# A change to a kernel

A Trainium2 kernel in Tile. Each change is traced through the code before it is run; then its result is given, and at the end why.

## The inputs

From the reference program:

~~~python
kernel_name = 'mk_prb_d1_jaxref_r4_6e888b'
~~~

The reference program's inputs, by name, type and shape:

~~~text
L0_attn_x: float32 [8, 1024, 256]
L0_attn_Wq: float32 [256, 256]
L0_attn_bq: float32 [256]
L0_attn_Wk: float32 [256, 256]
L0_attn_bk: float32 [256]
L0_attn_Wv: float32 [256, 256]
L0_attn_bv: float32 [256]
L0_attn_Wo: float32 [256, 256]
L0_attn_bo: float32 [256]
L0_ffn_Wg: float32 [256, 8]
L0_ffn_W1: float32 [8, 256, 352]
L0_ffn_W2: float32 [8, 256, 352]
L0_ffn_W3: float32 [8, 352, 256]
L0_ffn_Ws1: float32 [256, 704]
L0_ffn_Ws2: float32 [256, 704]
L0_ffn_Ws3: float32 [704, 256]
~~~

## The kernel

This version passes the check below. Parts that the changes do not touch are left out, as marked.

~~~python
from contextlib import ExitStack, nullcontext
import concourse.bass as bass
import concourse.tile as tile
from concourse import mybir
from concourse.masks import make_identity
from concourse._compat import with_exitstack
F32 = mybir.dt.float32
F32R = mybir.dt.float32r
I32 = mybir.dt.int32
U32 = mybir.dt.uint32
AF = mybir.ActivationFunctionType
ALU = mybir.AluOpType
AX = mybir.AxisListType
PSUM = bass.MemoryType.PSUM
DRAM = bass.MemoryType.DRAM
D = 256
H = 16
HD = 16
S = 1024
E = 8
HID = 352
# ... lines 22 to 31 stand in the diff
    nc = tc.nc
    NB = x.shape[0]
    NT = NB * S
    T = NT // 128
    NG = 2 * NT // GRP + E - 1
    def f32(a):
        return a.bitcast(F32) if a.dtype == F32R else a
    def dma(out, in_):
        return nc.sync.dma_start(out=f32(out), in_=f32(in_))
    const = ctx.enter_context(tc.tile_pool(name="const", bufs=1))
    sb = ctx.enter_context(tc.tile_pool(name="sb", bufs=2))
    ps = ctx.enter_context(tc.tile_pool(name="ps", bufs=2, space=PSUM))
# ... lines 44 to 50 stand in the diff
    xtd = [dr.tile([128, 2, 2, S], F32R, name=f"xtd{b}") for b in range(NB)]
    xsd = dr.tile([NG * GRP, D], F32, name="xsd")
    yd = dr.tile([NG * GRP, D], F32, name="yd")
    ident = const.tile([128, 128], F32, name="ident")
    make_identity(nc, ident)
    bqk = const.tile([128, 2, 2], F32, name="bqk")
    dma(out=bqk[:, 0, :], in_=bq.rearrange("(c p) -> p c", p=128))
    dma(out=bqk[:, 1, :], in_=bk.rearrange("(c p) -> p c", p=128))
    bvb = const.tile([128, D], F32, name="bvb")
    dma(out=bvb, in_=bv.partition_broadcast(128))
    bob = sb.tile([128, D], F32, tag="tanh", bufs=2, name="bob")
    dma(out=bob, in_=bo.partition_broadcast(128))
    def split(hi, lo, src):
# ... lines 64 to 74 stand in the diff
        dma(out=wqkv[i], in_=wt)
    wo = const.tile([128, 2, 4, D], F32R, name="wo")
    wos = sb.tile([128, 4, D], F32, tag="nat", bufs=2, name="wos")
    nc.vector.memset(wos, 0.0)
    for j in range(4):
        dma(out=wos[32 * j:32 * j + HD],
                          in_=Wo.rearrange("(g j d) n -> j d g n", j=4, d=HD)[j])
    split(wo[:, 0], wo[:, 1], wos)
    qst = [const.tile([128, S], F32R, name=f"qst{i}") for i in range(NSLOT)]
    kst = [const.tile([128, S], F32R, name=f"kst{i}") for i in range(NSLOT)]
    slope = const.tile([1, 2 * H], F32, name="slope")
    sl = const.tile([1, H], F32, name="sl")
    for h in range(H):
        nc.vector.memset(sl[:, h:h + 1], 1.0 / 2.0 ** (h / H))
    sl2 = slope.rearrange("o (h t) -> o h t", t=2)
    shi = const.tile([1, H], F32R, name="shi")
    nc.scalar.copy(shi, sl)
    nc.vector.tensor_copy(sl2[:, :, 0], shi.bitcast(F32))
    nc.vector.tensor_tensor(sl2[:, :, 1], sl, shi.bitcast(F32), ALU.subtract)
    qext = dr.tile([2 * H, S], F32R, name="qext")
    qes = sb.tile([2 * H, S], F32R, tag="nat", bufs=2, name="qes")
    onerow = sb.tile([1, 512], F32, tag="t", bufs=3, name="onerow")
    nc.vector.memset(onerow, 1.0)
    for hf in range(2):
        p = gen_bank([2 * H, 512], "slp")
        nc.tensor.matmul(p, slope, onerow, start=True, stop=True)
        nc.scalar.copy(qes[:, hf * 512:(hf + 1) * 512], p)
    dma(out=qext[:, :], in_=qes)
    posi = sb.tile([1, S], I32, tag="nat", bufs=2, name="posi")
    nc.gpsimd.iota(posi, pattern=[[1, S]], base=1 - S, channel_multiplier=0)
    pos = sb.tile([1, 2, S], F32R, tag="nat", bufs=2, name="pos")
    nc.vector.tensor_copy(pos[:, 0], posi)
    nc.vector.memset(pos[:, 1].bitcast(F32), 1.0)
    for i in range(NSLOT):
        for j in range(2):
            r = 64 * j + 48
            for e in range(4):
                dma(out=kst[i][r + e:r + e + 1], in_=pos[:, e // 2])
    vt = [const.tile([128, 8, H, HD + 1], F32, name=f"vt{i}") for i in range(2)]
    for v in vt:
        nc.gpsimd.memset(v[:, :, :, HD], 1.0)
    logits = const.tile([128, T, E], F32, name="logits")
    slots = const.tile([128, 2, T], U32, name="slots")
    prob = const.tile([128, 2, T], F32, name="prob")
    gexp = const.tile([1, NG], I32, name="gexp")
    def transpose_split(src, name):
        xt = sb.tile([128, 2, 2, GRP], F32R, tag="xT", bufs=3, name=name)
        p = gen_bank([128, 2, GRP], "tp")
        for c in range(2):
            for k in range(2):
                nc.tensor.transpose(p[:, c, k * 128:(k + 1) * 128],
                                    src[:, k, c * 128:(c + 1) * 128], ident)
# ... lines 127 to 165 stand in the diff
                    for (pa, pb) in PARTS:
                        nc.tensor.matmul(p, wg[:, pa, c], xtt[:, pb, c], start=n == 0, stop=n == 5)
# ... lines 168 to 228 stand in the diff
    def load_slot(t):
        if t >= 8 * NB:
            return
        b, s = divmod(t, 8)
        m, s = divmod(s, 4)
        for qk, dst in ((0, qst[t % NSLOT]), (1, kst[t % NSLOT])):
            nat = nats[b, m, qk]
            for j in range(2):
                h = 2 * s + j
                for r, part in enumerate((0, 1, 0) if qk == 0 else (0, 0, 1)):
                    r0 = 64 * j + HD * r
                    dma(out=dst[r0:r0 + HD], in_=nat[HD * h:HD * h + HD, part])
                if qk == 0:
                    hh = 8 * m + h
# ... lines 243 to 260 stand in the diff
        nc.scalar.copy(hl[:, 0], p)
        nc.vector.tensor_tensor(hl[:, 1], p, hl[:, 0].bitcast(F32), ALU.subtract)
        md = dr.tile([2, 32, 128], F32R, tag="md", bufs=2, name="md")
        dma(out=md.rearrange("r q t -> q r t"), in_=hl)
# ... lines 265 to 354 stand in the diff
        buf = [bt[:, i].rearrange("p (t e) -> p t e", e=E) for bt in big for i in range(3)]
        L = logits
        smt = sb.tile([128, 4, T], F32, tag="t", bufs=3, name="smt")
        sm = [smt[:, i] for i in range(4)]
        m1, m2, i1, r1 = sm
        ei = sb.tile([128, E], I32, tag="rei", bufs=1, name="ei")
        nc.gpsimd.iota(ei, pattern=[[1, E]], base=0, channel_multiplier=0)
        ef = sb.tile([128, E], F32, tag="ref", bufs=1, name="ef")
        nc.vector.tensor_copy(ef, ei)
        em = sb.tile([128, E], F32, tag="rem", bufs=1, name="em")
        nc.vector.tensor_scalar(em, ef, -float(E), None, ALU.add)
        def eb(t):
            return t.unsqueeze(1).to_broadcast([128, T, E])
        def tb(t):
            return t.unsqueeze(2).to_broadcast([128, T, E])
        oh1, oh2, L2, w, cum, u = buf
        def argtop(src, m, oh):
            nc.vector.tensor_reduce(m, src, AX.X, ALU.max)
            nc.vector.tensor_tensor(w, src, tb(m), ALU.is_equal)
            nc.vector.tensor_tensor(w, w, eb(em), ALU.mult)
            nc.vector.tensor_reduce(i1, w, AX.X, ALU.min)
            nc.vector.tensor_tensor(oh, eb(em), tb(i1), ALU.is_equal)
        argtop(L, m1, oh1)
        nc.vector.scalar_tensor_tensor(L2, oh1, -3.0e38, L, ALU.mult, ALU.add)
        argtop(L2, m2, oh2)
        nc.vector.tensor_tensor(m2, m2, m1, ALU.subtract)
        nc.scalar.activation(m2, m2, AF.Exp)
        nc.vector.tensor_scalar(m1, m2, 1.0, None, ALU.add)
        nc.vector.reciprocal(prob[:, 0], m1)
        nc.vector.tensor_tensor(prob[:, 1], m2, prob[:, 0], ALU.mult)
        nc.vector.tensor_tensor(w, oh1, oh2, ALU.add)
        upper = sb.tile([128, 128], F32, tag="h1", bufs=3, name="upper")
        nc.gpsimd.memset(upper, 1.0)
        nc.gpsimd.affine_select(out=upper, in_=upper, pattern=[[1, 128]], compare_op=ALU.is_gt,
                                fill=0.0, base=0, channel_multiplier=-1)
        ones = sb.tile([128, 128], F32, tag="h1", bufs=3, name="ones")
# ... lines 391 to 397 left out
        step = 1
        while step < T:
# ... lines 400 to 402 left out
            step *= 2
        cnt = sb.tile([128, E], I32, tag="rc", bufs=1, name="cnt")
        nc.vector.tensor_scalar(cnt, a[:, T - 1], float(GRP - 1), None, ALU.add)
        nc.vector.tensor_scalar(cnt, cnt, ~(GRP - 1), None, ALU.bitwise_and)
        end = sb.tile([128, 2, E], F32, tag="rend", bufs=1, name="end")
        pad = sb.tile([128, E], F32, tag="rpad", bufs=1, name="pad")
        nc.vector.tensor_copy(pad, cnt)
        nc.vector.tensor_copy(end[:, 0], pad)
        ea, eo = end[:, 0], end[:, 1]
        for step in (1, 2, 4):
            nc.vector.tensor_copy(eo[:, 0:step], ea[:, 0:step])
            nc.vector.tensor_tensor(eo[:, step:], ea[:, step:], ea[:, :E - step], ALU.add)
            ea, eo = eo, ea
        nc.vector.tensor_tensor(eo, ea, pad, ALU.subtract)
        nc.vector.tensor_tensor(c, a, tot.rearrange("p (t e) -> p t e", e=E), ALU.subtract)
        nc.vector.tensor_tensor(c, c, pre.rearrange("p (t e) -> p t e", e=E), ALU.add)
        nc.vector.tensor_tensor(c, c, eb(eo), ALU.add)
        for i, oh in enumerate((oh1, oh2)):
            nc.vector.tensor_tensor(w, c, oh, ALU.mult)
            nc.vector.tensor_reduce(r1, w, AX.X, ALU.add)
            nc.vector.tensor_copy(slots[:, i], r1)
        gi = sb.tile([1, NG], I32, tag="rgi", bufs=1, name="gi")
        nc.gpsimd.iota(gi, pattern=[[GRP, NG]], base=0, channel_multiplier=0)
        gf = sb.tile([1, NG], F32, tag="rgf", bufs=1, name="gf")
        nc.vector.tensor_copy(gf, gi)
        ge = sb.tile([1, NG, E], F32, tag="oh", bufs=1, name="ge")
        nc.vector.tensor_tensor(ge, gf.unsqueeze(2).to_broadcast([1, NG, E]),
                                ea[0:1].unsqueeze(1).to_broadcast([1, NG, E]), ALU.is_ge)
        nc.vector.tensor_reduce(gf, ge, AX.X, ALU.add)
# ... lines 432 to 603 stand in the diff
        'L0_ffn_W3', 'L0_ffn_Ws1', 'L0_ffn_Ws2', 'L0_ffn_Ws3']
def kernel(**inputs):
    import numpy as _np
    import concourse.bacc as _bacc
    import concourse.tile as _tile
    from concourse import mybir as _mybir
    from concourse.bass_utils import run_bass_kernel_spmd as _run
    nc = _bacc.Bacc("TRN2", target_bir_lowering=False, num_devices=1)
    arrays, args = {}, []
    for name in _INS:
        a = _np.ascontiguousarray(inputs[name])
        arrays[f"in_{name}_dram"] = a
        args.append(nc.dram_tensor(f"in_{name}_dram", a.shape, _mybir.dt.from_np(a.dtype), kind="ExternalInput").ap())
    args.append(nc.dram_tensor("out_0_dram", inputs['L0_attn_x'].shape, F32, kind="ExternalOutput").ap())
# ... lines 618 to 621 left out
~~~

## The check

Each version is built for the chip and then run in the instruction-level simulator with its race detector on. The run must end, and the outputs must be finite and agree with the reference within bounds. A version can fail by a data race, a semaphore race, a deadlock, NaN or inf, wrong values, a read of memory that it has not written, or a refusal by the build. The simulator fills memory that was never written with NaN and refuses most reads of bytes that still belong to an earlier tile. Tile gives a tile its slot at its first write; tiles of one tag take their slots in the order in which the code first writes them, while other ready work may be reordered; a deadlock over slots is found when the kernel is built.

## Change 1, to the kernel above

~~~diff
--- before.py
+++ after.py
@@ -22,10 +22,12 @@
 GRP = 256
 EPS = 1e-5
 BLK = ((0, 128), (128, 128), (256, 96))
-W1O, W2O, W3O, WCOLS = 0, 2 * HID, 4 * HID, 4 * HID + 3 * D
+W1O, W2O, W3O = 0, 2 * HID, 4 * HID
 PARTS = ((0, 0), (1, 0), (0, 1))
 KROWS = 50
 NSLOT = 5
+XSB = 3
+EB = 6
 @with_exitstack
 def block_kernel(ctx: ExitStack, tc, x, Wq, bq, Wk, bk, Wv, bv, Wo, bo,
                  Wg, W1, W2, W3, Ws1, Ws2, Ws3, out):
@@ -44,7 +46,8 @@
     dr = ctx.enter_context(tc.tile_pool(name="dr", bufs=1, space=DRAM))
     def gen_bank(shape, name):
         return ps.tile(shape, F32, tag="gen", bufs=3, name=name)
-    wd = dr.tile([E + 2, 128, 2 * WCOLS], F32R, name="wd")
+    w12d = dr.tile([E + 2, 128, 2 * W3O], F32R, name="w12d")
+    w3d = dr.tile([E + 2, 128, 6 * D], F32R, name="w3d")
     wqkv = dr.tile([3, 128, 2, 2, D], F32R, name="wqkv")
     base = [dr.tile([128, 8, D], F32, name=f"base{b}") for b in range(NB)]
     xhd = [dr.tile([128, 8, D], F32, name=f"xhd{b}") for b in range(NB)]
@@ -64,11 +67,11 @@
         nc.scalar.copy(hi, src)
         nc.vector.tensor_tensor(lo, src, hi.bitcast(F32), ALU.subtract)
     wg = const.tile([128, 2, 2, E], F32R, name="wg")
-    st = sb.tile([128, 2, E], F32, tag="xs", bufs=3, name="wgs")
+    st = sb.tile([128, 2, E], F32, tag="xs", bufs=XSB, name="wgs")
     dma(out=st, in_=Wg.rearrange("(c p) e -> p c e", p=128))
     split(wg[:, 0], wg[:, 1], st)
     for i, w in enumerate((Wq, Wk, Wv)):
-        st = sb.tile([128, 2, D], F32, tag="xs", bufs=3, name="wst")
+        st = sb.tile([128, 2, D], F32, tag="xs", bufs=XSB, name="wst")
         dma(out=st, in_=w.rearrange("(c p) n -> p c n", p=128))
         wt = sb.tile([128, 2, 2, D], F32R, tag="xT", bufs=3, name="wt")
         split(wt[:, 0], wt[:, 1], st)
@@ -127,39 +130,51 @@
         nc.scalar.copy(xt[:, 0], p)
         nc.vector.tensor_tensor(xt[:, 1], p, xt[:, 0].bitcast(F32), ALU.subtract)
         return xt
-    def norm(b):
+    def ln_half(b, q):
         xb = x[b].rearrange("(t p) d -> p t d", p=128)
-        for q in range(2):
-            nt = sb.tile([128, 2, 4, D], F32, tag="wb", bufs=2, name="ln")
-            xt, xh = nt[:, 0], nt[:, 1]
-            dma(out=xt, in_=xb[:, 4 * q:4 * q + 4])
-            stats = sb.tile([128, 4, 6], F32, tag="lns", bufs=2, name="stats")
-            mv = sb.tile([128, 4, 2], F32, tag="lnm", bufs=2, name="mv")
-            for k in range(4):
-                nc.vector.bn_stats(stats[:, k], xt[:, k])
-                nc.vector.bn_aggr(mv[:, k], stats[:, k])
-            ve = sb.tile([128, 4], F32, tag="ln1", bufs=2, name="ve")
-            nc.vector.tensor_scalar(ve, mv[:, :, 1], EPS, None, ALU.add)
-            sd = sb.tile([128, 4], F32, tag="ln2", bufs=2, name="sd")
-            nc.scalar.activation(sd, ve, AF.Sqrt)
-            r = sb.tile([128, 4], F32, tag="ln3", bufs=2, name="r")
-            nc.vector.reciprocal(r, sd)
-            w = sb.tile([128, 4], F32, tag="ln4", bufs=2, name="w")
-            nc.vector.tensor_tensor(w, r, r, ALU.mult)
-            nc.vector.tensor_tensor(w, w, ve, ALU.mult)
-            nc.vector.tensor_scalar(w, w, -0.5, 1.5, ALU.mult, ALU.add)
-            nc.vector.tensor_tensor(r, r, w, ALU.mult)
-            for k in range(4):
-                nc.vector.tensor_scalar(xh[:, k], xt[:, k], mv[:, k, 0:1], r[:, k:k + 1],
-                                        ALU.subtract, ALU.mult)
-            nc.gpsimd.tensor_tensor(xt, xt, bob.unsqueeze(1).to_broadcast([128, 4, D]), ALU.add)
-            dma(out=base[b][:, 4 * q:4 * q + 4], in_=xt)
-            dma(out=xhd[b][:, 4 * q:4 * q + 4], in_=xh)
-            for k in range(2):
-                u = 2 * q + k
-                xtt = transpose_split(xh[:, 2 * k:2 * k + 2], "xtt")
+        nt = sb.tile([128, 2, 4, D], F32, tag="w12", bufs=2, name="ln")
+        xt, xh = nt[:, 0], nt[:, 1]
+        dma(out=xt, in_=xb[:, 4 * q:4 * q + 4])
+        stats = sb.tile([128, 4, 6], F32, tag="lns", bufs=2, name="stats")
+        mv = sb.tile([128, 4, 2], F32, tag="lnm", bufs=2, name="mv")
+        for k in range(4):
+            nc.vector.bn_stats(stats[:, k], xt[:, k])
+            nc.vector.bn_aggr(mv[:, k], stats[:, k])
+        ve = sb.tile([128, 4], F32, tag="ln1", bufs=2, name="ve")
+        nc.vector.tensor_scalar(ve, mv[:, :, 1], EPS, None, ALU.add)
+        sd = sb.tile([128, 4], F32, tag="ln2", bufs=2, name="sd")
+        nc.scalar.activation(sd, ve, AF.Sqrt)
+        r = sb.tile([128, 4], F32, tag="ln3", bufs=2, name="r")
+        nc.vector.reciprocal(r, sd)
+        w = sb.tile([128, 4], F32, tag="ln4", bufs=2, name="w")
+        nc.vector.tensor_tensor(w, r, r, ALU.mult)
+        nc.vector.tensor_tensor(w, w, ve, ALU.mult)
+        nc.vector.tensor_scalar(w, w, -0.5, 1.5, ALU.mult, ALU.add)
+        nc.vector.tensor_tensor(r, r, w, ALU.mult)
+        for k in range(4):
+            nc.vector.tensor_scalar(xh[:, k], xt[:, k], mv[:, k, 0:1], r[:, k:k + 1],
+                                    ALU.subtract, ALU.mult)
+        nc.gpsimd.tensor_tensor(xt, xt, bob.unsqueeze(1).to_broadcast([128, 4, D]), ALU.add)
+        dma(out=base[b][:, 4 * q:4 * q + 4], in_=xt)
+        dma(out=xhd[b][:, 4 * q:4 * q + 4], in_=xh)
+        return xh
+    def norm(batches):
+        p1 = p2 = None
+        todo = [(b, u) for b in batches for u in range(4)] + [None, None]
+        xh = None
+        for it in todo:
+            n1 = n2 = None
+            if it is not None:
+                b, u = it
+                if u % 2 == 0:
+                    xh = ln_half(b, u // 2)
+                    yield 1
+                xtt = transpose_split(xh[:, 2 * (u % 2):2 * (u % 2) + 2], "xtt")
                 dma(out=xtd[b][:, :, :, u * GRP:(u + 1) * GRP], in_=xtt)
-                yield 900
+                n1 = (xtt, 8 * b + 2 * u)
+                yield 860
+            if p1 is not None:
+                xtt, t0 = p1
                 p = gen_bank([E, GRP], "lgp")
                 n = 0
                 for c in range(2):
@@ -168,61 +183,62 @@
                         n += 1
                 lg = sb.tile([E, GRP], F32, tag="h1", bufs=3, name="lg")
                 nc.scalar.copy(lg, p)
-                p2 = gen_bank([128, 2, E], "lgt")
+                n2 = (lg, t0)
+                yield 700
+            if p2 is not None:
+                lg, t0 = p2
+                p = gen_bank([128, 2, E], "lgt")
                 for m in range(2):
-                    nc.tensor.transpose(p2[:, m], lg[:, m * 128:(m + 1) * 128], ident[:E, :E])
-                t0 = b * 8 + 2 * u
-                nc.vector.tensor_copy(logits[:, t0:t0 + 2], p2)
-                yield 900
+                    nc.tensor.transpose(p[:, m], lg[:, m * 128:(m + 1) * 128], ident[:E, :E])
+                nc.vector.tensor_copy(logits[:, t0:t0 + 2], p)
+                yield 120
+            p1, p2 = n1, n2
     nats = {}
     def project(b, m):
-        xh = []
         for hf in range(2):
-            t = sb.tile([128, 2, 2, 512], F32R, tag="xTb", bufs=2, name="xtb")
-            dma(out=t, in_=xtd[b][:, :, :, hf * 512:(hf + 1) * 512])
-            xh.append(t)
-        for qk in range(2):
-            w = sb.tile([128, 2, 2, 128], F32R, tag="xs", bufs=3, name="wqk")
-            dma(out=w, in_=wqkv[qk][:, :, :, m * 128:(m + 1) * 128])
-            nat = sb.tile([128, 2, S], F32R, tag="nat", bufs=2, name="nat")
-            for hf in range(2):
+            xh = sb.tile([128, 2, 2, 512], F32R, tag="xTb", bufs=1, name="xtb")
+            dma(out=xh, in_=xtd[b][:, :, :, hf * 512:(hf + 1) * 512])
+            hs = slice(hf * 512, (hf + 1) * 512)
+            for qk in range(2):
+                if hf == 0:
+                    nats[b, m, qk] = sb.tile([128, 2, S], F32R, tag="nat", bufs=2, name="nat")
+                nat = nats[b, m, qk]
+                w = sb.tile([128, 2, 2, 128], F32R, tag="xs", bufs=XSB, name="wqk")
+                dma(out=w, in_=wqkv[qk][:, :, :, m * 128:(m + 1) * 128])
                 p = gen_bank([128, 512], "qp")
                 n = 0
                 for c in range(2):
                     for (pa, pb) in PARTS:
-                        nc.tensor.matmul(p, w[:, pa, c], xh[hf][:, pb, c],
-                                         start=n == 0, stop=n == 5)
+                        nc.tensor.matmul(p, w[:, pa, c], xh[:, pb, c], start=n == 0, stop=n == 5)
                         n += 1
                 t = sb.tile([128, 512], F32, tag="t", bufs=3, name="qf")
                 nc.vector.tensor_scalar(t, p, bqk[:, qk, m:m + 1],
                                         HD ** -0.5 if qk == 0 else 1.0, ALU.add, ALU.mult)
-                hs = slice(hf * 512, (hf + 1) * 512)
                 nc.scalar.copy(nat[:, 0, hs], t)
                 nc.gpsimd.tensor_tensor(nat[:, 1, hs], t, nat[:, 0, hs].bitcast(F32),
                                         ALU.subtract)
-            yield 2600
-            nats[b, m, qk] = nat
-        load_slot(8 * b + 4 * m)
-        if m == 0:
+                yield 1310
+            if m == 1:
+                continue
             wv = sb.tile([128, 2, 2, D], F32R, tag="xT", bufs=3, name="wvt")
             dma(out=wv, in_=wqkv[2])
             v = vt[b % 2]
-            for kp in range(4):
+            for kp in range(2):
                 p = gen_bank([128, 2, D], "vp")
                 for k in range(2):
                     kb = 2 * kp + k
-                    xx = xh[kb // 4]
                     n = 0
                     for c in range(2):
                         for (pa, pb) in PARTS:
-                            nc.tensor.matmul(
-                                p[:, k], xx[:, pa, c, (kb % 4) * 128:(kb % 4 + 1) * 128],
-                                wv[:, pb, c], start=n == 0, stop=n == 5)
+                            nc.tensor.matmul(p[:, k], xh[:, pa, c, kb * 128:(kb + 1) * 128],
+                                             wv[:, pb, c], start=n == 0, stop=n == 5)
                             n += 1
+                k0 = 4 * hf + 2 * kp
                 nc.vector.tensor_tensor(
-                    v[:, 2 * kp:2 * kp + 2, :, 0:HD], p.rearrange("p k (h d) -> p k h d", d=HD),
+                    v[:, k0:k0 + 2, :, 0:HD], p.rearrange("p k (h d) -> p k h d", d=HD),
                     bvb.rearrange("p (h d) -> p h d", d=HD).unsqueeze(1).to_broadcast([128, 2, H, HD]),
                     ALU.add)
+            yield 2620
     def stack(b, g, h):
         i = (8 * b + 2 * g + h // 2) % NSLOT
         return qst[i], kst[i], 64 * (h % 2)
@@ -243,18 +259,21 @@
                     dma(out=dst[64 * j + 48:64 * j + 50], in_=qext[2 * hh:2 * hh + 2])
     def rowmax(b, g):
         mx = sb.tile([128, 2, 4, 8], F32, tag="mx", bufs=2, name="mx")
-        for h in range(4):
-            q, k, r0 = stack(b, g, h)
+        for s in range(2):
             for qb in range(8):
                 for hf in range(2):
-                    p = ps.tile([128, 512], F32, tag="mx", bufs=2, name="mxp")
-                    nc.tensor.matmul(p, q[r0:r0 + KROWS, qb * 128:(qb + 1) * 128],
-                                     k[r0:r0 + KROWS, hf * 512:(hf + 1) * 512],
-                                     start=True, stop=True)
-                    nc.vector.tensor_reduce(mx[:, hf, h, qb:qb + 1], p, AX.X, ALU.max, negate=True)
-                    yield 1
+                    for h in (2 * s, 2 * s + 1):
+                        q, k, r0 = stack(b, g, h)
+                        p = ps.tile([128, 512], F32, tag="mx", bufs=2, name="mxp")
+                        nc.tensor.matmul(p, q[r0:r0 + KROWS, qb * 128:(qb + 1) * 128],
+                                         k[r0:r0 + KROWS, hf * 512:(hf + 1) * 512],
+                                         start=True, stop=True)
+                        nc.vector.tensor_reduce(mx[:, hf, h, qb:qb + 1], p, AX.X, ALU.max,
+                                                negate=True)
+                    yield 432
         nm = sb.tile([128, 32], F32, tag="nm", bufs=2, name="nm")
         nc.vector.tensor_tensor(nm.rearrange("p (h q) -> p h q", q=8), mx[:, 0], mx[:, 1], ALU.min)
+        yield 0
         p = gen_bank([32, 128], "nmt")
         nc.tensor.transpose(p, nm, ident)
         hl = sb.tile([32, 2, 128], F32R, tag="nmr", bufs=2, name="nmr")
@@ -265,90 +284,90 @@
         for h in range(4):
             q, k, r0 = stack(b, g, h)
             dma(out=q[r0 + 50:r0 + 52], in_=md[:, 8 * h:8 * h + 8].rearrange("r q t -> r (q t)"))
+        yield 210
     acc_of = {}
     o = ps.tile([128, 512], F32, tag="pv", bufs=1, name="o")
     nc.vector.memset(o, 0.0)
-    def attend(b, g):
-        v = vt[b % 2]
+    on = const.tile([128, 16, 32], F32, name="on")
+    nc.gpsimd.memset(on, 0.0)
+    def scores(b, g, qh, kb, h):
+        q, k, r0 = stack(b, g, h)
+        p = ps.tile([128, 512], F32, tag="st", bufs=2, name="st")
+        nc.tensor.matmul(p, k[r0:r0 + KROWS + 2, kb * 128:(kb + 1) * 128],
+                         q[r0:r0 + KROWS + 2, qh * 512:(qh + 1) * 512],
+                         start=True, stop=True)
+        e = sb.tile([128, 512], F32, tag="e", bufs=EB, name="e")
+        nc.scalar.activation(e, p, AF.Exp)
+        return e
+    def values(b, g, qh, kb, es):
+        for h in range(4):
+            nc.tensor.matmul(o[32 * h:32 * h + HD + 1], vt[b % 2][:, kb, 4 * g + h], es[h],
+                             start=kb == 0, stop=kb == 7, tile_position=(0, 32 * h))
+    def normalize(b, g, qh):
+        ot = sb.tile([128, 16, 32], F32, tag="t", bufs=3, name="ot")
+        nc.vector.transpose(ot.rearrange("p k t -> p (k t)"), o)
+        rc = sb.tile([128, 16], F32, tag="rc16", bufs=2, name="rcp")
+        nc.vector.reciprocal(rc, ot[:, :, HD])
+        nc.vector.tensor_tensor(on[:, :, 0:HD], ot[:, :, 0:HD],
+                                rc.unsqueeze(2).to_broadcast([128, 16, HD]), ALU.mult)
+        on2 = sb.tile([128, 512], F32, tag="t", bufs=3, name="on2")
+        nc.vector.transpose(on2, on.rearrange("p k t -> p (k t)"))
+        oh = sb.tile([128, 2, 512], F32R, tag="oh", bufs=1, name="oh")
+        nc.scalar.copy(oh[:, 0], on2)
+        nc.gpsimd.tensor_tensor(oh[:, 1], on2, oh[:, 0].bitcast(F32), ALU.subtract)
+        return oh
+    def outproj(b, g, qh, oh, tp):
+        if g == 0 and tp == 0:
+            acc_of[b, qh] = sb.tile([128, 4, D], F32, tag="acc", bufs=2, name="acc")
+        a = acc_of[b, qh]
+        p = gen_bank([128, 2, D], "op")
+        for k in range(2):
+            t0 = (2 * tp + k) * 128
+            for n, (pa, pb) in enumerate(PARTS):
+                nc.tensor.matmul(p[:, k], oh[:, pa, t0:t0 + 128], wo[:, pb, g],
+                                 start=n == 0, stop=n == 2)
+        at = a[:, 2 * tp:2 * tp + 2]
         if g == 0:
-            for qh in range(2):
-                acc_of[b, qh] = sb.tile([128, 4, D], F32, tag="acc", bufs=2, name="acc")
-        for qh in range(2):
-            def pv(kb, es):
-                for h in range(4):
-                    hh = 4 * g + h
-                    nc.tensor.matmul(o[32 * h:32 * h + HD + 1], v[:, kb, hh], es[h],
-                                     start=kb == 0, stop=kb == 7, tile_position=(0, 32 * h))
-            prev = None
-            for kb in range(8):
-                es = []
-                for h in range(4):
-                    q, k, r0 = stack(b, g, h)
-                    p = ps.tile([128, 512], F32, tag="st", bufs=2, name="st")
-                    nc.tensor.matmul(p, k[r0:r0 + KROWS + 2, kb * 128:(kb + 1) * 128],
-                                     q[r0:r0 + KROWS + 2, qh * 512:(qh + 1) * 512],
-                                     start=True, stop=True)
-                    e = sb.tile([128, 512], F32, tag="e", bufs=5, name="e")
-                    nc.scalar.activation(e, p, AF.Exp)
-                    es.append(e)
-                    if h == 1 and prev is not None:
-                        pv(kb - 1, prev)
-                prev = es
-                yield
-            pv(7, prev)
-            dn = sb.tile([128, 512], F32, tag="t", bufs=3, name="dn")
-            nc.vector.stream_shuffle(dn, o, [16] * 32)
-            nc.vector.reciprocal(dn, dn)
-            on = sb.tile([128, 512], F32, tag="t", bufs=3, name="on")
-            nc.vector.tensor_tensor(on, o, dn, ALU.mult)
-            oh = sb.tile([128, 2, 512], F32R, tag="oh", bufs=1, name="oh")
-            nc.scalar.copy(oh[:, 0], on)
-            nc.gpsimd.tensor_tensor(oh[:, 1], on, oh[:, 0].bitcast(F32), ALU.subtract)
-            a = acc_of[b, qh]
-            for tp in range(2):
-                p = gen_bank([128, 2, D], "op")
-                for k in range(2):
-                    t0 = (2 * tp + k) * 128
-                    for n, (pa, pb) in enumerate(PARTS):
-                        nc.tensor.matmul(p[:, k], oh[:, pa, t0:t0 + 128], wo[:, pb, g],
-                                         start=n == 0, stop=n == 2)
-                at = a[:, 2 * tp:2 * tp + 2]
-                if g == 0:
-                    nc.vector.tensor_copy(at, p)
-                    continue
-                nc.vector.tensor_tensor(at, at, p, ALU.add)
-                if g == 3:
-                    t0 = 4 * qh + 2 * tp
-                    bs = sb.tile([128, 2, D], F32, tag="xs", bufs=3, name="bsa")
-                    dma(out=bs, in_=base[b][:, t0:t0 + 2])
-                    nc.gpsimd.tensor_tensor(bs, bs, at, ALU.add)
-                    dma(out=target(b, t0)[:, t0:t0 + 2], in_=bs)
-    half_done = set()
+            nc.vector.tensor_copy(at, p)
+            return
+        nc.vector.tensor_tensor(at, at, p, ALU.add)
+        if g == 3:
+            t0 = 4 * qh + 2 * tp
+            bs = sb.tile([128, 2, D], F32, tag="xs", bufs=XSB, name="bsa")
+            dma(out=bs, in_=base[b][:, t0:t0 + 2])
+            nc.gpsimd.tensor_tensor(bs, bs, at, ALU.add)
+            dma(out=target(b, t0)[:, t0:t0 + 2], in_=bs)
+    parts_left = {}
     def target(b, t0):
-        if (b, t0) in half_done:
-            return outv[b]
-        half_done.add((b, t0))
-        return base[b]
+        n = parts_left.setdefault((b, t0), 3) - 1
+        parts_left[b, t0] = n
+        return base[b] if n else outv[b]
     outv = [out[b].rearrange("(t p) d -> p t d", p=128) for b in range(NB)]
+    def w12_tile(name):
+        return sb.tile([128, 2, W3O], F32R, tag="w12", bufs=2, name=name)
+    def w3_tile(name):
+        return sb.tile([128, 2, 3 * D], F32R, tag="w3", bufs=2, name=name)
+    def flat(t):
+        return t.rearrange("p t n -> p (t n)")
     def prep(e):
         if e < E:
             srcs = (W1[e], W2[e], W3[e])
         else:
-            o = (e - E) * HID
-            srcs = (Ws1[:, o:o + HID], Ws2[:, o:o + HID], Ws3[o:o + HID])
-        wb = sb.tile([128, 2, WCOLS], F32R, tag="wb", bufs=2, name="wbp")
-        for o, w in ((W1O, srcs[0]), (W2O, srcs[1])):
+            c0 = (e - E) * HID
+            srcs = (Ws1[:, c0:c0 + HID], Ws2[:, c0:c0 + HID], Ws3[c0:c0 + HID])
+        wb = w12_tile("w12p")
+        for c0, w in ((W1O, srcs[0]), (W2O, srcs[1])):
             st = sb.tile([128, 2, HID], F32, tag="hhl", bufs=2, name="wst")
             dma(out=st, in_=w.rearrange("(c p) n -> p c n", p=128))
-            st = st.rearrange("p c n -> p (c n)")
-            split(wb[:, 0, o:o + 2 * HID], wb[:, 1, o:o + 2 * HID], st)
+            split(wb[:, 0, c0:c0 + 2 * HID], wb[:, 1, c0:c0 + 2 * HID], flat(st))
+        dma(out=w12d[e], in_=flat(wb))
+        wb = w3_tile("w3p")
         st = sb.tile([128, 3, D], F32, tag="hhl", bufs=2, name="wst3")
         nc.gpsimd.memset(st[96:128, 2], 0.0)
         dma(out=st[:, 0:2], in_=srcs[2][0:256].rearrange("(c p) n -> p c n", p=128))
         dma(out=st[0:96, 2], in_=srcs[2][256:HID])
-        st = st.rearrange("p c n -> p (c n)")
-        split(wb[:, 0, W3O:], wb[:, 1, W3O:], st)
-        dma(out=wd[e], in_=wb.rearrange("p t n -> p (t n)"))
+        split(wb[:, 0], wb[:, 1], flat(st))
+        dma(out=w3d[e], in_=flat(wb))
     def route():
         n = T * E
         big = [sb.tile([128, 3, n], F32, tag="hhl", bufs=2, name=f"rt{i}") for i in range(2)]
@@ -432,172 +451,307 @@
         nc.vector.tensor_scalar(gf, gf, float(E - 1), None, ALU.min)
         nc.vector.tensor_copy(gexp, gf)
     def scatter():
-        for t in range(T):
-            xr = sb.tile([128, D], F32, tag="h1", bufs=3, name="xr")
-            dma(out=xr, in_=xhd[t // 8][:, t % 8])
-            for i in range(2):
-                ins = nc.gpsimd.indirect_dma_start(
-                    out=xsd[:, :],
-                    out_offset=bass.IndirectOffsetOnAxis(ap=slots[:, i, t:t + 1], axis=0),
-                    in_=xr, in_offset=None)
-                if t or i:
-                    tc.declare_no_dep(ins.ins, group="scatter", reason="each slot is one token's")
-                tc.add_to_no_dep_group("scatter", ins.ins)
-            if t % 4 == 3:
-                yield 1
-    def hidden(xt, wb, hh):
-        for n, (o, m) in enumerate(BLK):
-            p = gen_bank([128, 2, GRP], "ab")
-            for i, wo_ in enumerate((W1O, W2O)):
-                k = 0
-                for c in range(2):
-                    for (pa, pb) in PARTS:
-                        w0 = wo_ + c * HID + o
-                        nc.tensor.matmul(p[:m, i], wb[:, pa, w0:w0 + m], xt[:, pb, c],
-                                         start=k == 0, stop=k == 5)
-                        k += 1
-            t = sb.tile([128, GRP], F32, tag="tanh", bufs=2, name="th")
-            nc.scalar.activation(t[:m], p[:m, 0], AF.Tanh, scale=0.5)
-            nc.vector.scalar_tensor_tensor(t[:m], t[:m], 1.0, p[:m, 0], ALU.add, ALU.mult)
-            h = sb.tile([128, GRP], F32, tag="h1", bufs=3, name="h")
-            nc.vector.scalar_tensor_tensor(h[:m], t[:m], 0.5, p[:m, 1], ALU.mult, ALU.mult)
-            nc.scalar.copy(hh[:m, 0, n], h[:m])
-            nc.gpsimd.tensor_tensor(hh[:m, 1, n], h[:m], hh[:m, 0, n].bitcast(F32), ALU.subtract)
-            yield 1300
-    def down(p, hh, wb, first, last):
-        for k in range(2):
-            for n, (o, m) in enumerate(BLK):
-                for i, (pa, pb) in enumerate(PARTS):
-                    w0 = W3O + n * D
-                    nc.tensor.matmul(p[:, k], hh[:m, pa, n, k * 128:(k + 1) * 128],
-                                     wb[:m, pb, w0:w0 + D],
-                                     start=first and k == 0 and n == 0 and i == 0,
-                                     stop=last and k == 1 and n == 2 and i == 2)
-            yield 1000
+        for t in range(0, T, 2):
+            xr = sb.tile([128, 2, D], F32, tag=f"gy{t // 2 % 2}", bufs=1, name="xr")
+            dma(out=xr, in_=xhd[t // 8][:, t % 8:t % 8 + 2])
+            for k in range(2):
+                for i in range(2):
+                    ins = nc.gpsimd.indirect_dma_start(
+                        out=xsd[:, :],
+                        out_offset=bass.IndirectOffsetOnAxis(ap=slots[:, i, t + k:t + k + 1], axis=0),
+                        in_=xr[:, k], in_offset=None)
+                    if t or k or i:
+                        tc.declare_no_dep(ins.ins, group="scatter", reason="each slot is one token's")
+                    tc.add_to_no_dep_group("scatter", ins.ins)
+            yield
+    def hidden(xt, w, hh, n):
+        c0, m = BLK[n]
+        p = gen_bank([128, 2, GRP], "ab")
+        for i, wo_ in enumerate((W1O, W2O)):
+            k = 0
+            for c in range(2):
+                for (pa, pb) in PARTS:
+                    w0 = wo_ + c * HID + c0
+                    nc.tensor.matmul(p[:m, i], w[:, pa, w0:w0 + m], xt[:, pb, c],
+                                     start=k == 0, stop=k == 5)
+                    k += 1
+        t = sb.tile([128, GRP], F32, tag="tanh", bufs=2, name="th")
+        nc.scalar.activation(t[:m], p[:m, 0], AF.Tanh, scale=0.5)
+        nc.vector.scalar_tensor_tensor(t[:m], t[:m], 1.0, p[:m, 0], ALU.add, ALU.mult)
+        h = sb.tile([128, GRP], F32, tag="h1", bufs=3, name="h")
+        nc.vector.scalar_tensor_tensor(h[:m], t[:m], 0.5, p[:m, 1], ALU.mult, ALU.mult)
+        nc.scalar.copy(hh[:m, 0, n], h[:m])
+        nc.gpsimd.tensor_tensor(hh[:m, 1, n], h[:m], hh[:m, 0, n].bitcast(F32), ALU.subtract)
+        return 1310
+    def hh_tile():
+        return sb.tile([128, 2, 3, GRP], F32R, tag="hhl", bufs=2, name="hh")
+    def down(p, hh, w, k, first, last):
+        for n, (c0, m) in enumerate(BLK):
+            for i, (pa, pb) in enumerate(PARTS):
+                nc.tensor.matmul(p[:, k], hh[:m, pa, n, k * 128:(k + 1) * 128],
+                                 w[:m, pb, n * D:(n + 1) * D],
+                                 start=first and k == 0 and n == 0 and i == 0,
+                                 stop=last and k == 1 and n == 2 and i == 2)
+        return 980
     def experts():
         last = []
-        def load(g):
-            wb = sb.tile([128, 2, WCOLS], F32R, tag="wb", bufs=2, name="wb")
+        w12, w3, xs, xts, hhs = {}, {}, {}, {}, {}
+        def load(g, dst, src, t):
+            if g >= NG:
+                return
             with tc.issue_after(last[0]) if last else nullcontext():
                 e = nc.sync.value_load(gexp[0:1, g:g + 1], min_val=0, max_val=E - 1)
-                last[:] = [dma(out=wb.rearrange("p t n -> p (t n)"),
-                               in_=wd[bass.ds(e, 1)].rearrange("o p n -> (o p) n")).ins]
-            xs = sb.tile([128, 2, D], F32, tag="xs", bufs=3, name="xs")
-            dma(out=xs, in_=xsd[g * GRP:(g + 1) * GRP].rearrange("(k p) d -> p k d", p=128))
-            return wb, xs
-        def up(g, wb, xs):
-            xt = transpose_split(xs, "xt")
-            yield 900
-            hh = sb.tile([128, 2, 3, GRP], F32R, tag="hhl", bufs=2, name="hh")
-            yield from hidden(xt, wb, hh)
-            return hh
-        def fin(g, wb, hh):
+                last[:] = [dma(out=flat(t), in_=src[bass.ds(e, 1)].rearrange("o p n -> (o p) n")).ins]
+            dst[g] = t
+        def load_x(g):
+            if g < NG:
+                xs[g] = sb.tile([128, 2, D], F32, tag="xs", bufs=XSB, name="xs")
+                dma(out=xs[g], in_=xsd[g * GRP:(g + 1) * GRP].rearrange("(k p) d -> p k d", p=128))
+        def down_out(g):
             p = gen_bank([128, 2, D], "yp")
-            yield from down(p, hh, wb, True, True)
-            y = sb.tile([128, 2, D], F32, tag="xs", bufs=3, name="y")
+            for k in range(2):
+                yield down(p, hhs[g], w3[g], k, True, True)
+            y = sb.tile([128, 2, D], F32, tag="xs", bufs=XSB, name="y")
             nc.scalar.copy(y, p)
             dma(out=yd[g * GRP:(g + 1) * GRP].rearrange("(k p) d -> p k d", p=128), in_=y)
+        for g in range(2):
+            load_x(g)
+            load(g, w12, w12d, w12_tile("w12"))
+            load(g, w3, w3d, w3_tile("w3"))
+        xts[0] = transpose_split(xs[0], "xt")
+        yield 860
         for g in range(NG):
-            wb, xs = load(g)
-            hh = yield from up(g, wb, xs)
-            yield from fin(g, wb, hh)
-    shared_w = []
-    def shared(b):
-        if not shared_w:
-            for e in (E, E + 1):
-                wb = sb.tile([128, 2, WCOLS], F32R, tag="wb", bufs=2, name="wbs")
-                dma(out=wb.rearrange("p t n -> p (t n)"), in_=wd[e])
-                shared_w.append(wb)
-        for u in range(4):
-            xt = sb.tile([128, 2, 2, GRP], F32R, tag="xT", bufs=3, name="xtu")
-            dma(out=xt, in_=xtd[b][:, :, :, u * GRP:(u + 1) * GRP])
-            gy = []
-            for i in range(2):
-                gt = sb.tile([128, 2, D], F32, tag=f"gy{i}", bufs=1, name="gt")
-                for k in range(2):
-                    t = b * 8 + 2 * u + k
-                    nc.gpsimd.indirect_dma_start(
-                        out=gt[:, k], out_offset=None, in_=yd[:, :],
-                        in_offset=bass.IndirectOffsetOnAxis(ap=slots[:, i, t:t + 1], axis=0))
-                gy.append(gt)
-            p = None
-            for i in range(2):
-                hh = sb.tile([128, 2, 3, GRP], F32R, tag="hhl", bufs=2, name="hhs")
-                yield from hidden(xt, shared_w[i], hh)
-                if p is None:
-                    p = gen_bank([128, 2, D], "ysp")
-                yield from down(p, hh, shared_w[i], i == 0, i == 1)
-            bs = sb.tile([128, 2, D], F32, tag="xs", bufs=3, name="bs")
-            dma(out=bs, in_=base[b][:, 2 * u:2 * u + 2])
-            nc.vector.tensor_tensor(bs, bs, p, ALU.add)
+            hhs[g] = hh_tile()
+            yield hidden(xts[g], w12[g], hhs[g], 0)
+            if g > 0:
+                yield from down_out(g - 1)
+                if g + 1 < NG:
+                    load(g + 1, w3, w3d, w3_tile("w3"))
+            load_x(g + 2)
+            if g + 1 < NG:
+                xts[g + 1] = transpose_split(xs[g + 1], "xt")
+                yield 860
+            yield hidden(xts[g], w12[g], hhs[g], 1)
+            yield hidden(xts[g], w12[g], hhs[g], 2)
+            if g + 2 < NG:
+                load(g + 2, w12, w12d, w12_tile("w12"))
+        yield from down_out(NG - 1)
+    def combine(b, u, bs):
+        gy = []
+        for i in range(2):
+            gt = sb.tile([128, 2, D], F32, tag=f"gy{i}", bufs=1, name="gt")
+            for k in range(2):
+                t = b * 8 + 2 * u + k
+                nc.gpsimd.indirect_dma_start(
+                    out=gt[:, k], out_offset=None, in_=yd[:, :],
+                    in_offset=bass.IndirectOffsetOnAxis(ap=slots[:, i, t:t + 1], axis=0))
+            gy.append(gt)
+        def end():
             for i in range(2):
                 for k in range(2):
                     t = b * 8 + 2 * u + k
                     nc.vector.scalar_tensor_tensor(bs[:, k], gy[i][:, k], prob[:, i, t:t + 1],
                                                    bs[:, k], ALU.mult, ALU.add)
+        return end
+    def load_base(b, u):
+        bs = sb.tile([128, 2, D], F32, tag="xs", bufs=XSB, name="bs")
+        dma(out=bs, in_=base[b][:, 2 * u:2 * u + 2])
+        return bs
+    def shared(batches, with_experts):
+        w12, w3 = [], []
+        for e in (E, E + 1):
+            w12.append(w12_tile("w12s"))
+            dma(out=flat(w12[-1]), in_=w12d[e])
+            w3.append(w3_tile("w3s"))
+            dma(out=flat(w3[-1]), in_=w3d[e])
+        todo = [(b, u) for b in batches for u in range(4)]
+        xts = {}
+        def load_xt(i):
+            if i < len(todo):
+                b, u = todo[i]
+                xts[i] = sb.tile([128, 2, 2, GRP], F32R, tag="xT", bufs=3, name="xtu")
+                dma(out=xts[i], in_=xtd[b][:, :, :, u * GRP:(u + 1) * GRP])
+        def finish(b, u, p, hh):
+            for k in range(2):
+                yield down(p, hh, w3[1], k, False, True)
+            bs = load_base(b, u)
+            end = combine(b, u, bs) if with_experts else None
+            nc.vector.tensor_tensor(bs, bs, p, ALU.add)
+            if end:
+                end()
+                target(b, 2 * u)
             dma(out=target(b, 2 * u)[:, 2 * u:2 * u + 2], in_=bs)
-    late = NB - 3
-    ffn_order = list(range(max(late, 0), NB)) + list(range(late))
-    def drain(gen):
-        for _ in gen:
-            pass
+        load_xt(0)
+        last = None
+        for i, (b, u) in enumerate(todo):
+            load_xt(i + 1)
+            ha = hh_tile()
+            yield hidden(xts[i], w12[0], ha, 0)
+            if last:
+                yield from finish(*last)
+            yield hidden(xts[i], w12[0], ha, 1)
+            yield hidden(xts[i], w12[0], ha, 2)
+            hb = hh_tile()
+            yield hidden(xts[i], w12[1], hb, 0)
+            p = gen_bank([128, 2, D], "ysp")
+            for k in range(2):
+                yield down(p, ha, w3[0], k, True, False)
+            yield hidden(xts[i], w12[1], hb, 1)
+            yield hidden(xts[i], w12[1], hb, 2)
+            last = (b, u, p, hb)
+        yield from finish(*last)
+    def only_experts(batches):
+        for b in batches:
+            for u in range(4):
+                bs = load_base(b, u)
+                combine(b, u, bs)()
+                dma(out=target(b, 2 * u)[:, 2 * u:2 * u + 2], in_=bs)
+                yield 1
     zt = sb.tile([128, 4, D], F32, tag="acc", bufs=2, name="zt")
     nc.gpsimd.memset(zt, 0.0)
     zr = NG * GRP // 128
     zv = xsd.rearrange("(p r) d -> p r d", p=128)
-    for r in range(0, zr, 4):
-        n = min(4, zr - r)
-        dma(out=zv[:, r:r + n], in_=zt[:, :n])
-    drain(norm(0))
+    early = list(range(min(2, NB - 1)))
+    rest = [b for b in range(NB) if b not in early]
+    rest = rest[-3:] + rest[:-3]
+    def filler():
+        yield from norm([0])
+        yield None
+        for r in range(0, zr, 4):
+            n = min(4, zr - r)
+            dma(out=zv[:, r:r + n], in_=zt[:, :n])
+        ns = norm(range(1, NB))
+        for e in range(E + 2):
+            prep(e)
+            yield 1
+            for _ in range(10):
+                c = next(ns, None)
+                if c is not None:
+                    yield c
+        yield from ns
+        route()
+        yield 1
+        sc = scatter()
+        if early:
+            for c in shared(early, False):
+                yield c
+                next(sc, None)
+        for _ in sc:
+            pass
+        yield from experts()
+        yield from only_experts(early)
+        yield from shared(rest, True)
+    def drain(gen):
+        for _ in gen:
+            pass
+    norms = (NB - 1) * 4 * 1700
+    total = norms + NG * 6800 + NB * 4 * 11800 + NB * 16 * 1300 + (2 * NB - 1) * 5240 + NB * 5240
+    total += NB * 64 * (8 * 216 + 940)
+    fl = filler()
+    for c in fl:
+        if c is None:
+            break
     drain(project(0, 0))
     for t in range(1, 4):
         load_slot(t)
-    drain(rowmax(0, 0))
-    def filler():
-        for e in range(E + 2):
-            prep(e)
-            yield 1
-        for b in range(1, NB):
-            yield from norm(b)
-        route()
-        yield 1
-        yield from scatter()
-        yield from experts()
-        for b in ffn_order:
-            yield from shared(b)
-    total = (NB - 1) * 4 * 1800 + NG * 6800 + NB * 4 * 11800
-    units = NB * 64
-    fl = filler()
-    spent = 0.0
-    done = False
-    n = 0
-    for b in range(NB):
-        for g in range(4):
-            if g < 3:
-                mg = rowmax(b, g + 1)
-            else:
-                mg = rowmax(b + 1, 0) if b + 1 < NB else iter(())
-            pg = iter(())
+    if NB == 1:
+        drain(fl)
+    units = [(b, g, qh, kb) for b in range(NB) for g in range(4) for qh in range(2) for kb in range(8)]
+    spent = [0.0]
+    soon = []
+    done = [False]
+    def fill(until):
+        while spent[0] < until:
+            c = None if done[0] else next(fl, None)
+            if c is None:
+                done[0] = True
+                return
+            spent[0] += c
+    def step(gen):
+        c = next(gen, None)
+        if c is not None:
+            spent[0] += c
+        return c is not None
+    mg = rowmax(0, 0)
+    k = 0
+    while step(mg):
+        k += 1
+        if k % 2 == 0:
+            fill(spent[0] + 800)
+    spent[0] = 0.0
+    pg = mg = iter(())
+    prev = None
+    loaded = set()
+    tail_wait = [0]
+    for n, (b, g, qh, kb) in enumerate(units):
+        if qh == 0 and kb == 0:
             if g == 0:
                 pg = project(b, 1)
             elif g == 2 and b + 1 < NB:
                 pg = project(b + 1, 0)
-            for u, _ in enumerate(attend(b, g)):
-                for _ in range(4):
-                    next(mg, None)
-                if u % 4 == 1:
-                    next(pg, None)
-                n += 1
-                while not done and spent < total * n / units:
-                    c = next(fl, None)
+            if g < 3:
+                mg = rowmax(b, g + 1)
+            elif b + 1 < NB:
+                mg = rowmax(b + 1, 0)
+            tail = False
+        u = 8 * qh + kb
+        t0 = total * n / len(units)
+        t1 = total * (n + 1) / len(units)
+        es = [scores(b, g, qh, kb, h) for h in range(2)]
+        spent[0] += 432
+        if prev is not None:
+            values(*prev)
+            spent[0] += 940
+            if prev[3] == 7:
+                oh = normalize(*prev[:3])
+                for tp in range(2):
+                    soon.append((n + 1, lambda a=prev[:3], oh=oh, tp=tp: outproj(*a, oh, tp), 650))
+        def some_max(k):
+            for _ in range(k):
+                if not tail_wait[0]:
+                    c = next(mg, None)
                     if c is None:
-                        done = True
-                        break
-                    spent += c
+                        return
+                    spent[0] += c
+                    if c == 0:
+                        tail_wait[0] = n + 1
+                elif n >= tail_wait[0]:
+                    if not step(mg):
+                        return
+        if u == 0:
+            tail_wait = [0]
+        some_max(1 + (u % 2))
+        for w in [w for w in soon if w[0] <= n][:1]:
+            soon.remove(w)
+            w[1]()
+            spent[0] += w[2]
+        fill((t0 + t1) / 2)
+        es += [scores(b, g, qh, kb, h) for h in (2, 3)]
+        spent[0] += 432
+        some_max(1)
+        for w in [w for w in soon if w[0] <= n][:1]:
+            soon.remove(w)
+            w[1]()
+            spent[0] += w[2]
+        if u >= 1:
+            if not step(pg) and u < 15:
+                pass
+        fill(t1)
+        prev = (b, g, qh, kb, es)
+        if u == 15:
             drain(pg)
             drain(mg)
             for t in ((5, 6), (7,), (9, 10), (11,))[g]:
                 load_slot(8 * b + t)
+        if g in (0, 2) and u < 15 and (b, g) not in loaded and (b + (g == 2), 1 if g == 0 else 0, 1) in nats and u >= 10:
+            loaded.add((b, g))
+            load_slot(8 * b + 4 + (4 if g == 2 else 0))
+    values(*prev)
+    oh = normalize(*prev[:3])
+    for w in soon:
+        w[1]()
+    for tp in range(2):
+        outproj(*prev[:3], oh, tp)
     drain(fl)
 _INS = ['L0_attn_x', 'L0_attn_Wq', 'L0_attn_bq', 'L0_attn_Wk', 'L0_attn_bk', 'L0_attn_Wv',
         'L0_attn_bv', 'L0_attn_Wo', 'L0_attn_bo', 'L0_ffn_Wg', 'L0_ffn_W1', 'L0_ffn_W2',
~~~

### Trace

1. The diff, hunk by hunk.
   - Constants: `WCOLS` goes; `XSB = 3`, `EB = 6` come.
   - DRAM: `wd` becomes `w12d` and `w3d`. The `xs` tags take `XSB`.
   - `norm` becomes `ln_half` (tag `w12`) plus a three-stage pipeline over `gen` banks, `xT` and `h1`.
   - `project`: the `hf` loop is outermost, `xTb` has bufs 1, `nats` is filled at `hf == 0`, and the closing `load_slot(8 * b + 4 * m)` is removed.
   - `rowmax`: heads go in pairs, with new yields.
   - `attend` becomes `scores`, `values`, `normalize`, `outproj`; `on` is a const tile; `e` has six buffers.
   - `target` counts three parts.
   - `prep`, `scatter`, `hidden`, `down`, `experts` and `shared` are split over tags `w12`, `w3` and `gy0`/`gy1`.
   - The main loop is rewritten around `units`, `fill`, `soon`, `some_max` and an early `load_slot`.

2. Space. Old `wb` is 2*(4*352+768)*4 = 17408 bytes, twice. New `w12` is 11264 and `w3` is 6144, each twice, so the sum is the same 34816. `xTb` drops 8192. `e` adds 2048, `on` adds 2048, and `rc16` is small. The total shrinks.

3. Slots of `w12` during norm: can `xh` block? One half holds `ln` for about five yields, and a `prep` comes once per ten norm chunks. At most one `w12p` is therefore first written between `ln_half` and the second `transpose_split`. Two buffers cover that.

4. Experts. `load_x(0)`, `load_x(1)` and two `w12` and two `w3` tiles are primed. At g=0, `hidden` 0, 1 and 2 run, then `load(2, w12, ...)` takes the slot of g=0, whose reads are already in the code. At g=1, `down_out(0)` precedes `load(2, w3, ...)`. At g=NG-1 the loads are guarded. `hhl` holds g-1 and g only. The ring holds.

5. `target`. For an early batch, attention, shared and `only_experts` make three calls, and the last gets `outv`. For a later batch, attention makes one call and `finish` makes two, the last again giving `outv`. The counts agree whichever comes first.

6. `normalize`. `nc.vector.transpose` works on 32x32 blocks, as the Trainium skill's page on VectorE says, so `ot[32h+i, k, j]` is `o[32h+j, 32k+i]`. Column j=16 is the denominator. `o` was memset over all 128 partitions, so rows 17 to 31 of each quadrant are finite. `on` columns 16 to 31 are zero from the memset, and the second transpose restores the layout. `o` is read by `vector.transpose` before the next `values` with `kb == 0`, in program order, and Tile orders that.

7. Does `nats` membership let the early `load_slot` run before the second half is projected? `project(b, 1)` has four yields, stepped at u=1 to 4. `project(b+1, 0)` has six, stepped at u=1 to 6. The early load requires `u >= 10`. Both halves are traced by then, so this suspicion ends at that condition.

8. Which slots of `qst`/`kst` are loaded, and when? Each `t` needs one call.
   - Before the loop: `drain(project(0, 0))`, then `for t in range(1, 4): load_slot(t)`, giving t = 1, 2, 3.
   - At g=0, u>=10: `load_slot(8*b + 4)`. For b=0 that is t=4, slot 4.
   - End of g=0: 5 and 6 (slots 0, 1). End of g=1: 7 (slot 2).
   - g=2, u>=10: t=8 (slot 3). End of g=2: 9 and 10 (slots 4, 0). End of g=3: 11 (slot 1).
   - For b=1 the same pattern gives 12, 13, 14, and so on.
   
   The slot reuse is sound: t=5 replaces t=0 after all `scores` of g=0, and t=8 replaces t=3 after g=1.

9. The set in step 8 starts at 1. Who loads t=0? In the old code `project(0, 0)` reached `load_slot(8 * b + 4 * m)` = `load_slot(0)`. For `m == 0` the new `project` ends each `hf` with `yield 2620`, and it has no such call. The new `filler`, `norm` and `prep` have none either. The first-block load, `8 * b + 4 + (4 if g == 2 else 0)`, is at least 4. No printed line gives t=0.

10. Do readers of slot 0 come before any other writer? `mg = rowmax(0, 0)` runs right after the `range(1, 4)` loop. At s=0, qb=0, hf=0, h=0, `stack(0, 0, 0)` gives i = 0 % 5 = 0 and r0 = 0. The matmul reads `qst[0][0:50, 0:128]` and `kst[0][0:50, 0:512]`. The writers of `kst[0]` so far are the `pos` DMAs to rows 48 to 51 and 112 to 115. Rows 0 to 47 have none. `qst[0]` has no writer at all: its rows 48 and 49 come from the `qext` DMA in `load_slot`, and rows 50 and 51 from `md` after `rowmax`. The next writer is `load_slot(5)` at the end of g=0. Heads 0 and 1 of block 0 therefore read bytes that were never written.

11. Could an earlier failure intervene? The filler steps before this point are `norm([0])` only. Its stages write `xtd[0]` and `logits` before use, and `xtb` reads `xtd[0]` after its four DMAs. In `experts`, `issue_after` uses `last[0]` after it is set. `tail_wait` is bound before `some_max` runs. `gen` has three banks with `ysp` held long, and the scheduler takes slots from a free pool. Nothing found there stops the build first.

12. Weighing. The missing load of slot 0 is certain on every schedule and is met at the first `rowmax` matmul. The bytes are unwritten, so the forecast is a read of memory that was never written. If it were let through, the fill would turn the maxima and scores of heads 0 and 1 into NaN, which is the neighbouring outcome. The other places closed.

Verdict before the run: it reads memory that it has not written, or goes out of bounds (chance of passing: 3 in 100).

### Result

The version read memory that it had not written, or went out of bounds.

~~~text
RuntimeError: Attempt to read data for sbuf tensor qst0_139 (id: 20) accessed memory that's uninitialized
~~~

## Trying a fix

Steps 9 and 10 of the trace found this fault. The message's `qst0` is the tile that `stack(0, 0, 0)` returns, read by the first matmul of `rowmax(0, 0)` before any write. The repair loads t=0 after `drain(project(0, 0))` and before that call.

~~~diff
--- before.py
+++ after.py
@@ -653,5 +653,5 @@
             break
     drain(project(0, 0))
-    for t in range(1, 4):
+    for t in range(4):
         load_slot(t)
     if NB == 1:
~~~

`load_slot(0)` fills rows 0 to 47 and 64 to 111 of `qst[0]` and the matching projected rows of `kst[0]` from complete `nats` tiles, and rows 48, 49, 112 and 113 of `qst[0]` from `qext`. Every later t still has one load, and t=5 replaces t=0 only after group 0. No tile or space is added. What remains: the `oh` tile is now held across a fill that may run `route`, which shares that single buffer. The outprojection reads no data from `route`, so a pass is likelier. Chance of passing: 76 in 100.

The patched version passed the check.

The run confirms that the load of t=0 was the only fault the check could see; the patched version was not run on a chip. The patch cures the fault: each t below `8 * NB` now has one load, and no order is added beyond the reads of real data. It gives up nothing of the change, and no other printed load needs mending. The `oh` buffer, which `route` shares, caused no deadlock when the kernel was built.

## Why change 1 failed

The deciding rule is that a tile must be written before it is read; it comes from the check's text and from the code. Before change 1, `project(0, 0)` called `load_slot(8 * b + 4 * m)` after its q and k projections, and that call protected the first reader.

On a chip (not run) heads 0 and 1 of batch 0 would compute scores from whatever SBUF held, so the result would be wrong.

The trace in hindsight. The forecast was right, and by the true cause. Steps 9 and 10 decided it, and they hold in what the verdict needs.

One statement in step 10 is false: "The next writer is `load_slot(5)` at the end of g=0". `rowmax(0, 0)` itself ends with DMAs into `q[r0 + 50:r0 + 52]`, so rows 50, 51, 114 and 115 of `qst[0]` are written before that. The verdict does not change, since these writes come after the failing read and lie outside the rows that `rowmax` reads, 0 to 49 and 64 to 113. Step 1 calls the removed `load_slot(8 * b + 4 * m)` "closing"; for `m == 0` the value projection followed it, which changes nothing in the verdict.

The failing run reached the simulator, so its build had already settled step 11 on `gen` banks; the patched version leaves those lines alone and passes.

To carry over. When a call is taken out of a generator and replaced by calls in a new main loop, list every index that the old calls covered and find a new caller for each, above all the first index used before the loop begins.
